# Rotary embedding of queries and keys: the cosine product moves to GpSimd, fed by a ScalarE copy of the projection bank

A Trainium2 kernel in raw Bass, reviewed for correctness before it was run.

## The reference

~~~python
import numpy as np
import jax
import jax.numpy as jnp
def _softmax(x, axis=-1):
    return jax.nn.softmax(x, axis=axis)
def _gelu(x):
    return jax.nn.gelu(x, approximate=True)
def _silu(x):
    return jax.nn.silu(x)
def _sigmoid(x):
    return jax.nn.sigmoid(x)
def _layernorm(x, axis=-1, eps=1e-05):
    m = jnp.mean(x, axis=axis, keepdims=True)
    v = jnp.var(x, axis=axis, keepdims=True)
    return (x - m) / jnp.sqrt(v + eps)
def _scatter_add(tgt, idx, src, axis=0):
    return tgt.at[idx].add(src)
def _segment_sum(src, seg, n):
    return jax.ops.segment_sum(src, seg, n)
kernel_name = 'mk_decoder_preln_d1_seqx_r4_bcca39'
def setup_inputs(seed: int=0):
    np.random.seed(seed)
    _w = jnp.asarray
    def _rec_inputs():
        import jax
        import jax.numpy as jnp
        _rk = jax.random.key(seed)
        x = 7.22e-05 + 1 * jax.random.normal(jax.random.fold_in(_rk, 1), (4, 512, 512), jnp.float32)
        _lenS = 512 - jax.random.randint(jax.random.fold_in(_rk, 7), (4,), 0, max(1, 512 // 4) + 1, jnp.int32)
        _lenS2 = 512 - jax.random.randint(jax.random.fold_in(_rk, 8), (4,), 0, max(1, 512 // 4) + 1, jnp.int32)
        _ctx_1024P = jax.random.normal(jax.random.fold_in(_rk, 11), (4, 16, 256), jnp.float32)
        _ctx_1024c = jax.random.dirichlet(jax.random.fold_in(_rk, 511), 0.3 * jnp.ones((16,), jnp.float32), (4, 512))
        _ctx_1024t = jnp.einsum('bsk,bkd->bsd', _ctx_1024c, _ctx_1024P)
        _ctx_1024t = _ctx_1024t * jax.lax.rsqrt(jnp.mean(jnp.square(_ctx_1024t)) + 1e-12) * 0.953939
        ctx_1024 = 2.81802e-05 + 1.00001 * (_ctx_1024t + 0.3 * jax.random.normal(jax.random.fold_in(_rk, 611), (4, 512, 256), jnp.float32))
        return (x, ctx_1024)
    x, ctx_1024 = _rec_inputs()
    def _L0_attn_setup():
        import jax, jax.numpy as jnp
        import numpy as np
        NUM_HEADS = 16
        ROPE_BASE = 10000.0
        def build_rope_cache(seq_len, n_elem):
            theta = 1.0 / ROPE_BASE ** (jnp.arange(0, n_elem, 2, dtype=jnp.float32) / n_elem)
            idx_theta = jnp.outer(jnp.arange(seq_len, dtype=jnp.float32), theta)
            return jnp.stack([jnp.cos(idx_theta), jnp.sin(idx_theta)], axis=-1)
        def apply_rope(x, rope):
            B, H, T, D = x.shape
            xt = x.transpose(0, 2, 1, 3)
            xs = xt.reshape(B, T, H, D // 2, 2)
            rc = rope[:T].reshape(1, T, 1, D // 2, 2)
            cos, sin = (rc[..., 0], rc[..., 1])
            x0, x1 = (xs[..., 0], xs[..., 1])
            out = jnp.stack([x0 * cos - x1 * sin, x1 * cos + x0 * sin], axis=-1)
            return out.reshape(B, T, H, D).transpose(0, 2, 1, 3)
        key = jax.random.key(seed)
        k1, k2, k3 = jax.random.split(key, 3)
        B, T, C = (2, 512, 512)
        x = jax.random.normal(k1, (B, T, C), dtype=jnp.float32)
        w_atten = jax.random.normal(k2, (3 * C, C), dtype=jnp.float32) * (1.0 / np.sqrt(C))
        w_proj = jax.random.normal(k3, (C, C), dtype=jnp.float32) * (1.0 / np.sqrt(C))
        return {'x': x, 'w_atten': w_atten, 'w_proj': w_proj}
    _L0_attn_all = _L0_attn_setup()
    _L0_attn_in = {k: v for k, v in _L0_attn_all.items() if k in ('w_atten', 'w_proj')}
    del _L0_attn_all
    def _L0_xattn_setup():
        import jax, jax.numpy as jnp
        import numpy as np
        key = jax.random.key(seed)
        ks = jax.random.split(key, 6)
        B, L, N, C, D = (8, 128, 512, 256, 128)
        return {'teacher_logits': jax.random.normal(ks[0], (B, L, N), dtype=jnp.float32), 'teacher_features': jax.random.normal(ks[1], (B, N, C), dtype=jnp.float32), 'Wq': jax.random.normal(ks[2], (D, C), dtype=jnp.float32) * (1.0 / np.sqrt(C)), 'bq': jnp.zeros((D,), dtype=jnp.float32), 'Wk': jax.random.normal(ks[3], (D, C), dtype=jnp.float32) * (1.0 / np.sqrt(C)), 'bk': jnp.zeros((D,), dtype=jnp.float32)}
    _L0_xattn_all = _L0_xattn_setup()
    _L0_xattn_in = {k: v for k, v in _L0_xattn_all.items() if k in ('Wq', 'bq', 'Wk', 'bk')}
    del _L0_xattn_all
    def _L0_ffn_setup():
        import jax, jax.numpy as jnp
        import numpy as np
        E = 8
        TOP_K = 2
        D = 512
        DE = 352
        DS = 704
        B, S = (2, 512)
        key = jax.random.key(seed)
        ks = jax.random.split(key, 8)
        std = 0.02
        return {'x': jax.random.normal(ks[0], (B, S, D), jnp.float32), 'W_router': jax.random.normal(ks[1], (D, E), jnp.float32) * std, 'We_gate': jax.random.normal(ks[2], (E, D, DE), jnp.float32) * std, 'We_up': jax.random.normal(ks[3], (E, D, DE), jnp.float32) * std, 'We_down': jax.random.normal(ks[4], (E, DE, D), jnp.float32) * std, 'Ws_gate': jax.random.normal(ks[5], (D, DS), jnp.float32) * std, 'Ws_up': jax.random.normal(ks[6], (D, DS), jnp.float32) * std, 'Ws_down': jax.random.normal(ks[7], (DS, D), jnp.float32) * std}
    _L0_ffn_all = _L0_ffn_setup()
    _L0_ffn_in = {k: v for k, v in _L0_ffn_all.items() if k in ('W_router', 'We_gate', 'We_up', 'We_down', 'Ws_gate', 'Ws_up', 'Ws_down')}
    del _L0_ffn_all
    return {'x': x, 'ctx_1024': ctx_1024, 'L0_attn_w_atten': _L0_attn_in['w_atten'], 'L0_attn_w_proj': _L0_attn_in['w_proj'], 'L0_xattn_Wq': _L0_xattn_in['Wq'], 'L0_xattn_bq': _L0_xattn_in['bq'], 'L0_xattn_Wk': _L0_xattn_in['Wk'], 'L0_xattn_bk': _L0_xattn_in['bk'], 'L0_ffn_W_router': _L0_ffn_in['W_router'], 'L0_ffn_We_gate': _L0_ffn_in['We_gate'], 'L0_ffn_We_up': _L0_ffn_in['We_up'], 'L0_ffn_We_down': _L0_ffn_in['We_down'], 'L0_ffn_Ws_gate': _L0_ffn_in['Ws_gate'], 'L0_ffn_Ws_up': _L0_ffn_in['Ws_up'], 'L0_ffn_Ws_down': _L0_ffn_in['Ws_down']}
def reference(x, ctx_1024, L0_attn_w_atten, L0_attn_w_proj, L0_xattn_Wq, L0_xattn_bq, L0_xattn_Wk, L0_xattn_bk, L0_ffn_W_router, L0_ffn_We_gate, L0_ffn_We_up, L0_ffn_We_down, L0_ffn_Ws_gate, L0_ffn_Ws_up, L0_ffn_Ws_down):
    import jax
    import jax.numpy as jnp
    def _L0_attn_ref(x, w_atten, w_proj):
        import jax, jax.numpy as jnp
        import numpy as np
        NUM_HEADS = 16
        ROPE_BASE = 10000.0
        def build_rope_cache(seq_len, n_elem):
            theta = 1.0 / ROPE_BASE ** (jnp.arange(0, n_elem, 2, dtype=jnp.float32) / n_elem)
            idx_theta = jnp.outer(jnp.arange(seq_len, dtype=jnp.float32), theta)
            return jnp.stack([jnp.cos(idx_theta), jnp.sin(idx_theta)], axis=-1)
        def apply_rope(x, rope):
            B, H, T, D = x.shape
            xt = x.transpose(0, 2, 1, 3)
            xs = xt.reshape(B, T, H, D // 2, 2)
            rc = rope[:T].reshape(1, T, 1, D // 2, 2)
            cos, sin = (rc[..., 0], rc[..., 1])
            x0, x1 = (xs[..., 0], xs[..., 1])
            out = jnp.stack([x0 * cos - x1 * sin, x1 * cos + x0 * sin], axis=-1)
            return out.reshape(B, T, H, D).transpose(0, 2, 1, 3)
        B, T, C = x.shape
        H = NUM_HEADS
        D = C // H
        qkv = x @ w_atten.T
        q, k, v = jnp.split(qkv, 3, axis=2)
        q = q.reshape(B, T, H, D).transpose(0, 2, 1, 3)
        k = k.reshape(B, T, H, D).transpose(0, 2, 1, 3)
        v = v.reshape(B, T, H, D).transpose(0, 2, 1, 3)
        rope = build_rope_cache(T, D)
        q = apply_rope(q, rope)
        k = apply_rope(k, rope)
        att = jnp.einsum('bhqd,bhkd->bhqk', q, k) * (1.0 / jnp.sqrt(jnp.float32(D)))
        causal = jnp.tril(jnp.ones((T, T), dtype=bool))
        att = jnp.where(causal[None, None], att, jnp.float32(-jnp.inf))
        att = jax.nn.softmax(att, axis=-1)
        y = jnp.einsum('bhqk,bhkd->bhqd', att, v)
        y = y.transpose(0, 2, 1, 3).reshape(B, T, C)
        return y @ w_proj.T
    def _L0_xattn_ref(teacher_logits, teacher_features, Wq, bq, Wk, bk):
        import jax, jax.numpy as jnp
        import numpy as np
        query = jnp.einsum('bnc,dc->bnd', teacher_features, Wq) + bq
        key = jnp.einsum('bnc,dc->bnd', teacher_features, Wk) + bk
        energy = jnp.einsum('bnd,bmd->bnm', query, key)
        attention = jax.nn.softmax(energy, axis=-1)
        x_m = jnp.einsum('bln,bmn->blm', teacher_logits, attention)
        return x_m
    def _L0_ffn_ref(x, W_router, We_gate, We_up, We_down, Ws_gate, Ws_up, Ws_down):
        import jax, jax.numpy as jnp
        import numpy as np
        E = 8
        TOP_K = 2
        D = 512
        DE = 352
        DS = 704
        B, S = (2, 512)
        b, s, d = x.shape
        shared = jax.nn.silu(x @ Ws_gate) * (x @ Ws_up) @ Ws_down
        scores = jax.nn.softmax(x @ W_router, axis=-1)
        topk_vals, topk_idx = jax.lax.top_k(scores, TOP_K)
        onehot = jax.nn.one_hot(topk_idx, E, dtype=x.dtype)
        combine = jnp.einsum('bsk,bske->bse', topk_vals, onehot)
        combine = combine.reshape(b * s, E)
        xf = x.reshape(b * s, d)
        h = jax.nn.silu(jnp.einsum('td,edh->eth', xf, We_gate)) * jnp.einsum('td,edh->eth', xf, We_up)
        y_all = jnp.einsum('eth,ehd->etd', h, We_down)
        routed = jnp.einsum('etd,te->td', y_all, combine)
        return routed.reshape(b, s, d) + shared
    x = x + _L0_attn_ref(_layernorm(x, axis=-1), L0_attn_w_atten, L0_attn_w_proj)
    x = x + _L0_xattn_ref(_layernorm(x, axis=-1), ctx_1024, L0_xattn_Wq, L0_xattn_bq, L0_xattn_Wk, L0_xattn_bk)
    x = x + _L0_ffn_ref(_layernorm(x, axis=-1), L0_ffn_W_router, L0_ffn_We_gate, L0_ffn_We_up, L0_ffn_We_down, L0_ffn_Ws_gate, L0_ffn_Ws_up, L0_ffn_Ws_down)
    return x
_drawn_inputs = setup_inputs
def setup_inputs(seed=0):
    import zlib
    import numpy as np
    out = dict(_drawn_inputs(seed))
    spreads = {'L0_xattn_bq': (0.0, 0.1), 'L0_xattn_bk': (0.0, 2.0)}
    factors = {'L0_ffn_W_router': 7.125,
     'L0_ffn_We_gate': 6.398,
     'L0_ffn_We_up': 6.244,
     'L0_ffn_We_down': 6.263,
     'L0_ffn_Ws_gate': 8.0,
     'L0_ffn_Ws_up': 8.0,
     'L0_ffn_Ws_down': 8.0}
    for name, (base, spread) in spreads.items():
        noise = np.random.default_rng([zlib.crc32(name.encode()), seed]).standard_normal(out[name].shape)
        drawn = base * np.exp(spread * noise) if base else spread * noise
        out[name] = jnp.asarray(drawn.astype(out[name].dtype))
    for name, factor in factors.items():
        out[name] = (out[name] * factor).astype(out[name].dtype)
    return out
~~~

## The kernel before

This version passed the check below.

Parts that the change does not touch are left out, as marked.

~~~python
from contextlib import ExitStack
import numpy as np
import concourse.bass as bass
from concourse import mybir
P = 128
F32 = mybir.dt.float32
F32R = mybir.dt.float32r
I32 = mybir.dt.int32
ALU = mybir.AluOpType
ACT = mybir.ActivationFunctionType
AX_X = mybir.AxisListType.X
BATCHES, TOKENS, DIM = 4, 512, 512
CTX = 256
HEADS, HDIM = 16, 32
EXPERTS, EDIM = 8, 352
SHARED = 2
SLOTS = EXPERTS + SHARED
TT = TOKENS // P
TILES = BATCHES * TT
CC = DIM // P
GROUPS = HEADS * HDIM // P
GH = P // HDIM
STEPS = GROUPS * TT
LEAST = 2
ROUTED_TILES = 2 * TILES + 2 * (EXPERTS - 2)
SLOT_COLS = ROUTED_TILES + 2
GU_SIZE, D_SIZE = SLOTS * 2 * DIM * EDIM, SLOTS * EDIM * DIM
EXP_LAG, INVERT_LAG, TURN_LAG, WEIGH_LAG = 1, 2, 3, 4
HCHUNKS = [(f * P, min(P, EDIM - f * P)) for f in range((EDIM + P - 1) // P)]
NF = len(HCHUNKS)
EPS = 1e-5
SCALE = float(HDIM) ** -0.5
MASKED = -1e30
LOWEST = -3e38
def build(nc, x, ctxT, waT, wpT, wqT, wkT, bq, bk, wr, we, cosT, sinT, out):
    with ExitStack() as stack:
        def sb(name, shape, dt=F32):
            return stack.enter_context(nc.sbuf_tensor(name, shape, dt))
        def sem(name):
            return stack.enter_context(nc.semaphore(name))
# ... lines 41 to 46 left out
        xn3_d = nc.dram_tensor("xn3_d", [BATCHES * TOKENS, DIM], F32).ap()
        y_d = nc.dram_tensor("y_d", [ROUTED_TILES * P, DIM], F32).ap()
        attention = stack.enter_context(ExitStack())
        def sb(name, shape, dt=F32):
            return attention.enter_context(nc.sbuf_tensor(name, shape, dt))
# ... lines 52 to 99 left out
        def sb(name, shape, dt=F32):
            return stack.enter_context(nc.sbuf_tensor(name, shape, dt))
# ... lines 102 to 132 left out
        G_BANK, U_BANK, HT_BANK, Y_BANK, COUNT_BANK = 0, 1, 2, 5, 7
# ... lines 134 to 160 left out
        ps = stack.enter_context(nc.psum_tensor("ps", [P, 8, 512], F32))
        S_BANK, T_BANK, O_BANK, QK_BANK, X_BANK = 0, 2, 4, 5, 6
        PROJ_BANKS = (S_BANK, S_BANK + 1, X_BANK, X_BANK + 1)
        NEXT_BANK = QK_BANK
        V_BANKS = (O_BANK, T_BANK, T_BANK + 1, O_BANK)
        VALUES = {3 * t + at: (t, chunks) for t in range(TT) for at, chunks in enumerate(((0, 1), (2,), (3,)))}
        VALUE_COPIES = {3 * t + 3: t for t in range(TT)}
        QK_PLACES = {0: (0, (0, 1)), 1: (0, (2, 3)), 3: (1, (0, 1)), 4: (1, (2, 3))}
        ROPE_PLACES = {2: (0, (0,)), 4: (0, (1,)), 5: (1, (0,)), 7: (1, (1,))}
        CTX_QK = {1: 0, 2: 1}
        LN2_TURNS = {4: (0,), 5: (1,), 7: (2,), 8: (3,)}
        ENERGIES = {10: (0,), 11: (1,), 20: (2,), 21: (3,)}
        E_MAX, E_EXP, E_DIVIDE, E_TURN, E_COPY = 1, 2, 4, 5, 7
        MIXES = {28 + TT * t + c: (t, c) for t in range(TT) for c in range(TT)}
        MIX_ADDS = {28 + TT * t + TT: (t,) for t in range(TT)}
# ... lines 176 to 180 left out
        ROUTES = {56 + t: t for t in range(TT)}
        ROUTE, END_ROUTE = 64, 60
        CROSS_PLACES = END_ROUTE + 2
        NEXT_STATS = {22: (0, 1), 23: (2, 3)}
        NEXT_VARIANCE = 24
        NEXT_SCALES = {26: 0, 27: 1, 29: 2, 30: 3}
        NEXT_TURNS = {40: 0, 42: 1, 44: 2, 46: 3}
        NEXT_QK = 48
        PROJECTIONS = {64 + (GROUPS - 1) * t + g: (t, g) for t in range(TT) for g in range(GROUPS - 1)}
        SPLIT_PLACES = (56, 60, 64, 68, 72, 76)
        CONSTS, LANE_PART = 7, 4
        SHARED_PLACES = 1 + 3 * TILES
        NEXT_SPLIT = 15
        ROUTE_PLACE = CROSS_PLACES // 2 - 1
        BOTH_PLACE, COUNT_PLACE, SUM_PLACE, EXPERT_PLACE, ROW_PLACE, SLOT_PLACE = 33, 34, 35, 36, 37, 38
        COLUMN_PLACES = (39, 40)
        LANE_PLACES = (39, 40, 41, 41, 42, 42, 43, 43)
        TABLE_PLACE = 44
        LAG, STORE_LAG = 2, 5
# ... lines 200 to 203 left out
        def next_ln(b):
            return 1 if isinstance(b, int) and b == 0 else b * 3
        def third_ln(b, last):
            return b * 3 if last else b * 3 + 1
        def route_place(p):
            return END_ROUTE if isinstance(p, int) and p == BATCHES - 1 else ROUTE
        END_LN = 3 * BATCHES - 2
        INVERSE_COLS = [slice(TOKENS - P, TOKENS)] * (TT - 1) + [slice(TOKENS - 2 * P, TOKENS - P)]
        def turned_inverses(r):
            n = r - TURN_LAG
            return ([n - 1] if 0 < n <= STEPS and n % TT == 0 else []) + ([n] if 0 <= n < STEPS and n % TT < TT - 1 else [])
        def queries_keys(place, b, last, table):
            group, at = divmod(place, STEPS)
            if at in table and group + 1 < GROUPS:
                yield (b, group + 1) + table[at]
            if place - NEXT_QK in table and not last:
                yield (b + 1, 0) + table[place - NEXT_QK]
        x_loaded = sem("x_loaded")
        wa_loaded = sem("wa_loaded")
        tables_loaded = sem("tables_loaded")
        w_loaded = sem("w_loaded")
        ctx_loaded = sem("ctx_loaded")
        consts = sem("consts")
        zeroed = sem("zeroed")
        ln_stats = sem("ln_stats")
        ln_var = sem("ln_var")
        ln_rstd = sem("ln_rstd")
        ln_xn = sem("ln_xn")
        ln_tr = sem("ln_tr")
        ln_xnT = sem("ln_xnT")
        v_mm = sem("v_mm")
        v_done = sem("v_done")
        qk_mm = sem("qk_mm")
        qk_used = sem("qk_used")
        rope_link = sem("rope_link")
        rope_sine = sem("rope_sine")
        rope_done = sem("rope_done")
        stacked = sem("stacked")
        s_mm = sem("s_mm")
        s_masked = sem("s_masked")
        nb_done = sem("nb_done")
        exp_done = sem("exp_done")
        rsum_done = sem("rsum_done")
        inverted = sem("inverted")
        inverse_mm = sem("inverse_mm")
        inverse_done = sem("inverse_done")
        pT_mm = sem("pT_mm")
        pT_done = sem("pT_done")
        pv_mm = sem("pv_mm")
        yT_done = sem("yT_done")
        proj_mm = sem("proj_mm")
        proj_added = sem("proj_added")
# ... lines 256 to 284 left out
        table_mm = sem("table_mm")
        table_made = sem("table_made")
        cur_copied = sem("cur_copied")
        y_stored = sem("y_stored")
        y_all = sem("y_all")
        y_cleared = sem("y_cleared")
        pick_loaded = [sem("pick_loaded0"), sem("pick_loaded1")]
        acc_link = sem("acc_link")
        stored = sem("stored")
        waited = sem("waited")
        def pass_wait(eng):
            eng.nop().then_inc(waited, 1)
        W_LOADS = 7
        STACK = 2 * 3 * 16
        ROUTER_LINKS = 19
        ROPE_LINKS = 4
        def weight_chunks(gu, d):
            return ([gu[:, i:i + 2, :] for i in range(0, 2 * CC, 2)] +
                    [d[:, 0:NF - 1, :], d[0:HCHUNKS[-1][1], NF - 1, :]])
        WC = CC + 2
        RAW = 3 * 16
        def block_range(eng, e):
            lo = eng.value_load(first_i[0:1, bass.ds(e, 1)], min_val=0, max_val=ROUTED_TILES - LEAST)
            hi = eng.value_load(first_i[0:1, bass.ds(e + 1, 1)], min_val=LEAST, max_val=ROUTED_TILES)
            return lo, hi
        x_v = x.rearrange("(b t p) d -> b p t d", p=P, t=TT)
        out_v = out.rearrange("(t p) d -> p t d", p=P)
        xn3_v = xn3_d.rearrange("(t p) d -> p t d", p=P)
        ctx_v = ctxT.rearrange("b (c p) n -> p (b c) n", p=P)
        NCTX = CTX // P
        block = stack.enter_context(nc.Block())
        @block.sync
        def _(sp):
# ... lines 318 to 321 left out
            def stack_heads(b, g):
                for i, (stacks, parts) in enumerate(((qs, (rope_b, rope_b, rope_a)), (ks, (rope_b, rope_a, rope_b)))):
                    sp.wait_ge(rope_done, b * (2 * GROUPS) + (2 * g + i + 1))
                    for j, part in enumerate(parts):
                        sp.dma_start(stacks[j * HDIM:(j + 1) * HDIM, g % 2, :, :].bitcast(F32),
                                     part[i][:]).then_inc(stacked, 16)
            def store_xn3(p, ln):
                sp.wait_ge(ln_xn, ln * TT + TT)
                sp.dma_start(xn3_v[:, bass.ds(p * TT, TT), :], xn[:]).then_inc(xn3_stored, 16)
            loads = [(wa_loaded, [(wa_sb[:], waT.rearrange("(c p) n -> p c n", p=P))]),
                     (tables_loaded, [(cos_sb[:], cosT), (sin_sb[:], sinT)]),
                     (w_loaded, [(wp_sb[:], wpT.rearrange("(c p) n -> p c n", p=P)),
                                 (wq_sb[:], wqT.rearrange("(c p) n -> p c n", p=P)),
# ... lines 335 to 345 left out
            def load_weights(s):
                if not isinstance(s, int) or s:
                    sp.wait_ge(lo_made, s * WC)
                f0, fn = HCHUNKS[-1]
# ... lines 350 to 373 left out
            BEFORE_LAST = 9
            load_context(BATCHES - 1)
            sp.wait_ge(yT_done, BATCHES * GROUPS)
            load_tokens(0)
            load_weights(1)
# ... lines 379 to 403 left out
            sp.wait_ge(y_stored, total * 16 + 16)
            sp.nop().then_inc(y_all, 1)
            for j in range(TILES + 3, 2 * TILES + STORE_LAG):
                if j < 2 * TILES:
# ... lines 408 to 414 left out
            sp.wait_ge(stored, 16 * TILES)
        @block.gpsimd
        def _(pool):
            nc.gpsimd.memset(ident[:], 0.0).then_inc(zeroed, 1)
            nc.gpsimd.memset(mask[:], 0.0).then_inc(zeroed, 1)
            nc.gpsimd.memset(power[:], -0.5).then_inc(zeroed, 1)
            pool.wait_ge(zeroed, 3)
            nc.gpsimd.affine_select(out=ident[:], in_=ident[:], compare_op=ALU.not_equal, fill=1.0, base=0,
                                    pattern=[[-1, P]], channel_multiplier=1).then_inc(consts, 1)
            diag = mask[:, TOKENS - P:TOKENS]
            nc.gpsimd.affine_select(out=diag, in_=diag, compare_op=ALU.is_ge, fill=MASKED, base=0,
                                    pattern=[[-1, P]], channel_multiplier=1).then_inc(consts, 1)
            nc.gpsimd.iota(iota8[:], pattern=[[0, TT], [1, EXPERTS]], base=0, channel_multiplier=0,
                           allow_small_or_imprecise_dtypes=True).then_inc(consts, 1)
            def root(ln):
                pool.wait_ge(ln_var, ln + 1)
                nc.gpsimd.tensor_tensor(rstd[:], veps[:], power[:], ALU.pow).then_inc(ln_rstd, 1)
            def rotate(b, g):
                for i in range(2):
                    e = b * (2 * GROUPS) + (2 * g + i)
                    low, high = rope_a[i], rope_b[i]
                    pool.wait_ge(rope_link, e * ROPE_LINKS + 1)
                    nc.gpsimd.tensor_tensor(low[:], low[:], sin_sb[:], ALU.mult).then_inc(rope_sine, 1)
                    pool.wait_ge(rope_link, e * ROPE_LINKS + 4)
                    nc.gpsimd.tensor_tensor(low[:].bitcast(F32R), low[:], high[:], ALU.subtract).then_inc(rope_done, 1)
            def beside(b, last=False):
                if not isinstance(b, int) or b:
                    root(second_ln(b))
                rotate(b, 1)
                rotate(b, 2)
                if not last:
                    root(next_ln(b))
                rotate(b, 3)
                if not isinstance(b, int) or b:
                    root(third_ln(b, last))
                if not last:
                    rotate(b + 1, 0)
            root(0)
            pool.wait_ge(tables_loaded, 32)
            rotate(0, 0)
            beside(0)
            with pool.Fori(1, BATCHES - 1) as b:
                beside(b)
            beside(BATCHES - 1, last=True)
            root(BATCHES * 3 - 2)
            root(BATCHES * 3 - 1)
            pool.wait_ge(r_link, BATCHES * ROUTER_LINKS)
            pool.wait_ge(xn3_stored, 16 * BATCHES + 1)
            nc.gpsimd.iota(lanes[:], pattern=[[1, P]], base=0, channel_multiplier=0,
                           allow_small_or_imprecise_dtypes=True).then_inc(consts_b, 1)
            nc.gpsimd.iota(columns[:], pattern=[[1, SLOT_COLS]], base=0, channel_multiplier=0,
                           allow_small_or_imprecise_dtypes=True).then_inc(consts_b, 1)
            nc.gpsimd.memset(tri[:], 1.0).then_inc(zeroed, 1)
            nc.gpsimd.memset(ones[:], 1.0).then_inc(consts_b, 1)
            nc.gpsimd.memset(zero_row[:], 0.0).then_inc(consts_b, 1)
            nc.gpsimd.iota(tok[:], pattern=[[P, TILES]], base=0, channel_multiplier=1,
                           allow_small_or_imprecise_dtypes=True).then_inc(consts_b, 1)
            nc.gpsimd.iota(steps[:], pattern=[[0, EXPERTS], [P, TILES - LEAST]], base=LEAST * P, channel_multiplier=0,
                           allow_small_or_imprecise_dtypes=True).then_inc(consts_b, 1)
            pool.wait_ge(zeroed, 4)
            nc.gpsimd.affine_select(out=tri[:], in_=tri[:], compare_op=ALU.is_ge, fill=0.0, base=-1,
                                    pattern=[[1, P]], channel_multiplier=-1).then_inc(consts_b, 1)
            for k in range(2):
                part = in_column[:, k * TILES:(k + 1) * TILES, :]
                pool.wait_ge(columns_marked, k + 1)
                nc.gpsimd.tensor_tensor(part, part.bitcast(F32), tok[:].unsqueeze(2).to_broadcast([P, TILES, SLOT_COLS]),
                                        ALU.mult).then_inc(columns_made, 1)
            pool.wait_ge(table_made, 1)
            def gather(j):
                nc.gpsimd.tensor_copy(table_cur[:], table[:, bass.ds(j, 1)]).then_inc(cur_copied, 1)
                pool.wait_ge(cur_copied, j + 1)
                pass_wait(pool)
                pool.indirect_dma_start(out=routed.x[:], out_offset=None, in_=xn3_d,
                                        in_offset=bass.IndirectOffsetOnAxis(ap=table_cur[:, 0:1], axis=0))\
                    .then_inc(routed.x_loaded, 16)
            gather(0)
            total = pool.value_load(first_i[0:1, EXPERTS:EXPERTS + 1], min_val=EXPERTS * LEAST, max_val=ROUTED_TILES)
            with pool.Fori(0, total) as j:
                pool.wait_ge(routed.x_turned, j + 1)
                pass_wait(pool)
                gather(j + 1)
            pool.wait_ge(y_all, 1)
            for t in range(TILES):
                if t >= 2:
                    pool.wait_ge(acc_link, 2 * (t - 1))
                for k in range(2):
                    pool.indirect_dma_start(out=picked[:, t % 2, k, :], out_offset=None, in_=y_d,
                                            in_offset=bass.IndirectOffsetOnAxis(ap=slot_i[:, k, t:t + 1], axis=0))\
                        .then_inc(pick_loaded[t % 2], 16)
        @block.scalar
        def _(act):
            def copy_turned(dst, ln, tiles, banks=(X_BANK, X_BANK + 1)):
                for t in tiles:
                    act.wait_ge(ln_tr, ln * TT + t + 1)
                    nc.scalar.copy(dst[:, :, t * P:(t + 1) * P],
                                   ps[:, banks[t % 2], :].rearrange("p (c n) -> p c n", c=CC)).then_inc(ln_xnT, 1)
            def exponentials(b, n, h):
                w = (n % TT + 1) * P
                if h == 0:
                    act.wait_ge(nb_done, b * STEPS + n + 1)
                pr = probs[n % TT][:, h, 0:w]
                nc.scalar.activation(pr, pr, ACT.Exp, bias=nb[:, n % 2, h:h + 1], scale=SCALE,
                                     accum_out=sums[:, n % 2, h:h + 1]).then_inc(exp_done, 1)
            def copy_probsT(b, n, h):
                w = (n % TT + 1) * P
                if n >= 2 and h == 0:
                    act.wait_ge(pv_mm, b * STEPS + n - 1)
                act.wait_ge(pT_mm, b * HEADS * TT + GH * n + h + 1)
                nc.scalar.copy(probsT[n % 2][:, h, 0:w], ps[:, T_BANK + h % 2, 0:w]).then_inc(pT_done, 1)
            def copy_inverse(b, n):
                g, i = divmod(n, TT)
                if n == 0 and (not isinstance(b, int) or b):
                    act.wait_ge(proj_mm, b * TT)
                act.wait_ge(inverse_mm, b * STEPS + n + 1)
                nc.scalar.copy(yT[:, g, i * P:(i + 1) * P], ps[:, T_BANK, INVERSE_COLS[i]])\
                    .then_inc(inverse_done, 1)
            def cross(p, ln2, ln3, place):
                if place - 1 in CTX_QK:
                    i = CTX_QK[place - 1]
                    act.wait_ge(qk2_mm, p * 2 + i + 1)
                    nc.scalar.activation((q2, k2)[i][:], ps[:, X_BANK + i, :], ACT.Identity, bias=bias_sb[:, i:i + 1],
                                         scale=1.0).then_inc(qk2_done, 1)
                copy_turned(xn_xT, ln2, LN2_TURNS.get(place - 1, ()))
                for t in ENERGIES.get(place - E_EXP, ()):
                    act.wait_ge(e_nb, p * TT + t + 1)
                    nc.scalar.activation(att[:, t % 2, :], ps[:, X_BANK + t % 2, :], ACT.Exp, bias=a_nb[:, t:t + 1],
                                         scale=1.0, accum_out=a_sums[:, t:t + 1]).then_inc(e_exp, 1)
                for t in ENERGIES.get(place - E_COPY, ()):
                    act.wait_ge(aT_mm, p * TT + t + 1)
                    nc.scalar.copy(attT[:, :, t * P:(t + 1) * P],
                                   ps[:, X_BANK + t % 2, :].rearrange("p (c n) -> p c n", c=TT)).then_inc(aT_done, 1)
                copy_turned(xn_xT, ln3, LN3_TURNS.get(place - 1, ()))
                if place == route_place(p):
                    act.wait_ge(r_shift, p + 1)
                    nc.scalar.activation(r_sc[:], r_t[:], ACT.Exp).then_inc(r_exp, 1)
            def high_part(n, buf, i):
                src, dst = weight_chunks(gu_raw, d_raw)[i], weight_chunks(gu_hi[buf], d_hi[buf])[i]
                nc.scalar.copy(dst, src).then_inc(hi_made, 1)
            def copy_values(b, place):
                if place in VALUE_COPIES:
                    t = VALUE_COPIES[place]
                    act.wait_ge(v_mm, b * TT + t + 1)
                    nc.scalar.copy(v_sb[:, t, :], ps[:, V_BANKS[t], :]).then_inc(v_done, 1)
            def attend(b, p, last=False):
                if p is None:
                    for place in range(STEPS):
                        copy_values(b, place)
                for r in range(STEPS + WEIGH_LAG):
                    for h in range(GH):
                        if 0 <= r - EXP_LAG < STEPS:
                            exponentials(b, r - EXP_LAG, h)
                        if 0 <= r - TURN_LAG < STEPS:
                            copy_probsT(b, r - TURN_LAG, h)
                        if h == 0:
                            for n in turned_inverses(r):
                                copy_inverse(b, n)
                        place = GH * r + h
                        if p is not None:
                            copy_values(b, place)
                        if p is not None:
                            cross(p, second_ln(b), third_ln(b, last), place)
                        if place - 1 in NEXT_TURNS and not last:
                            act.wait_ge(qk_mm, b * (2 * GROUPS) + 2 * GROUPS)
                            copy_turned(xnT, next_ln(b), (NEXT_TURNS[place - 1],), (NEXT_BANK, NEXT_BANK))
                        if place in SPLIT_PLACES and last:
                            if place == SPLIT_PLACES[0]:
                                act.wait_ge(raw_loaded, RAW)
                                act.wait_ge(stacked, BATCHES * GROUPS * STACK)
                            high_part(0, 0, SPLIT_PLACES.index(place))
            copy_turned(xnT, 0, range(TT))
            attend(0, None)
            act.wait_ge(w_loaded, 16 * W_LOADS)
            with act.Fori(1, BATCHES - 1) as b:
                attend(b, b - 1)
            attend(BATCHES - 1, BATCHES - 2, last=True)
            def split(n, buf):
                act.wait_ge(raw_loaded, n * RAW + RAW)
                for i in range(WC):
                    high_part(n, buf, i)
            def turn(path, j):
                act.wait_ge(path.x_turned, j + 1)
                nc.scalar.copy(path.xT_hi[:], ps[:, path.xT_bank, :].rearrange("p (c n) -> p c n", c=CC))\
                    .then_inc(path.xT_hi_done, 1)
            def silu(path, j):
                act.wait_ge(path.gu_mm, j + 1)
                nc.scalar.activation(sg[:], ps[:, G_BANK, 0:EDIM], ACT.Silu).then_inc(path.sg_done, 1)
            def hidden_high(path, j):
                act.wait_ge(path.hT_mm, j + 1)
                nc.scalar.copy(h_hi[:], ps[:, HT_BANK, 0:NF * P].rearrange("p (f n) -> p f n", f=NF))\
                    .then_inc(path.h_hi_done, 1)
            def put_routed(j):
                act.wait_ge(routed.y_mm, j + 1)
                act.wait_ge(y_stored, j * 16 + 16)
                nc.scalar.copy(y_sb[:], ps[:, Y_BANK, :]).then_inc(routed.y_out, 1)
            turn(shared, 0)
            for place in range(SHARED_PLACES):
# ... lines 611 to 620 left out
                if place - NEXT_SPLIT in range(WC):
                    if place == NEXT_SPLIT:
                        act.wait_ge(raw_loaded, 2 * RAW)
                    high_part(1, 1, place - NEXT_SPLIT)
            hidden_high(shared, TILES - 1)
            act.wait_ge(slots_ready, 2)
            for e in range(EXPERTS):
                lo, hi = block_range(act, e)
                if e == 0:
                    lo = 0
# ... lines 631 to 635 left out
                if e == 0:
                    act.wait_ge(shared.y_mm, TILES)
                split(e + 2, e % 2)
                with act.Fori(lo + 1, hi) as j:
                    silu(routed, j)
                    turn(routed, j + 1)
                    put_routed(j - 1)
                    hidden_high(routed, j)
            for j in range(TILES, 2 * TILES):
# ... lines 645 to 647 left out
                if j == TILES:
                    total = act.value_load(first_i[0:1, EXPERTS:EXPERTS + 1], min_val=EXPERTS * LEAST, max_val=ROUTED_TILES)
                    put_routed(total - 1)
                hidden_high(shared, j)
        @block.tensor
        def _(pe):
            pe.wait_ge(consts, 3)
            def turn_tile(ln, t, src, bank):
                for c in range(CC):
                    last = nc.tensor.transpose(ps[:, bank, c * P:(c + 1) * P], src[:, t, c * P:(c + 1) * P], ident[:])
                last.then_inc(ln_tr, 1)
            def turn_ln(ln, tiles, src, free):
                for t in tiles:
                    pe.wait_ge(ln_xn, ln * TT + t + 1)
                    if t < 2:
                        pe.wait_ge(free[t][0], free[t][1])
                    else:
                        pe.wait_ge(ln_xnT, ln * TT + t - 1)
                    turn_tile(ln, t, src, X_BANK + t % 2)
            def turn_next(b, t):
                ln = next_ln(b)
                pe.wait_ge(ln_xn, ln * TT + t + 1)
                if t == 0:
                    pe.wait_ge(qk_used, b * (2 * GROUPS) + 2 * GROUPS)
                else:
                    pe.wait_ge(ln_xnT, ln * TT + t)
                turn_tile(ln, t, xn1, NEXT_BANK)
            def project_qk(b, g, i, chunks):
                e = 2 * g + i
                if chunks[0] == 0 and (not isinstance(b, int) or b or e):
                    pe.wait_ge(qk_used, b * (2 * GROUPS) + e)
                for c in chunks:
                    col = i * DIM + g * P
                    last = nc.tensor.matmul(ps[:, QK_BANK, :], wa_sb[:, c, col:col + P], xnT[:, c, :],
                                            start=(c == 0), stop=(c == CC - 1))
                if CC - 1 in chunks:
                    last.then_inc(qk_mm, 1)
            def scores(b, n, h):
                g, i = divmod(n, TT)
                w = max((i + 1) * P, 2 * P)
                if h == 0:
                    pe.wait_ge(stacked, b * (GROUPS * STACK) + (g + 1) * STACK)
                if n or h >= 2:
                    pe.wait_ge(s_masked, b * HEADS * TT + GH * n + h - 1)
                nc.tensor.matmul(ps[:, S_BANK + h % 2, 0:w], qs[:, g % 2, h, i * P:(i + 1) * P],
                                 ks[:, g % 2, h, 0:w],
                                 start=True, stop=True).then_inc(s_mm, 1)
            def turn_probs(b, n, h):
                pe.wait_ge(exp_done, b * HEADS * TT + GH * n + h + 1)
                if n or h >= 2:
                    pe.wait_ge(pT_done, b * HEADS * TT + GH * n + h - 1)
                if h == 2:
# ... lines 700 to 710 left out
            def weigh(b, n, j):
                g, i = divmod(n, TT)
                if j == 0:
                    pe.wait_ge(pT_done, b * HEADS * TT + GH * n + GH)
                    if i == 0 and g >= 1:
                        pe.wait_ge(yT_done, b * GROUPS + g)
                for h in range(GH):
                    last = nc.tensor.matmul(ps[h * HDIM:(h + 1) * HDIM, O_BANK, i * P:(i + 1) * P],
# ... lines 719 to 723 left out
            def project_out(b, t, g):
                out_mm = nc.tensor.matmul(ps[:, PROJ_BANKS[t], :], yT[:, g, t * P:(t + 1) * P], wp_sb[:, g, :],
                                          start=(g == 0), stop=(g == GROUPS - 1))
                if g == GROUPS - 1:
                    out_mm.then_inc(proj_mm, 1)
            def project_last(p):
                pe.wait_ge(yT_done, p * GROUPS + GROUPS)
                for t in range(TT):
                    project_out(p, t, GROUPS - 1)
# ... lines 733 to 786 left out
            def attend(b, p, last=False):
# ... lines 788 to 794 left out
                for r in range(STEPS + WEIGH_LAG):
# ... lines 796 to 801 left out
                    for h in range(GH):
# ... lines 803 to 814 left out
                        if place in PROJECTIONS:
                            t, g = PROJECTIONS[place]
                            if g == 0 and t == 0:
                                if p is None:
                                    pe.wait_ge(w_loaded, 16 * W_LOADS)
                                pe.wait_ge(s_masked, b * (HEADS * TT) + HEADS * TT)
                                pe.wait_ge(yT_done, b * GROUPS + (GROUPS - 1))
                            if g == 0 and t == 2 and p is not None:
                                pe.wait_ge(r_shift, p + 1)
# ... lines 824 to 946 left out
        def _(dve):
            dve.nop().then_inc(xn3_stored, 1)
            dve.wait_ge(x_loaded, 16)
            dve.wait_ge(consts, 3)
# ... lines 951 to 961 left out
            def scale(dst, b, ln, t):
                if t == 0:
                    if not isinstance(ln, int) or ln:
                        dve.wait_ge(ln_tr, ln * TT)
                    dve.wait_ge(ln_rstd, ln + 1)
                nc.vector.tensor_scalar(dst[:, t, :], acc[:, bass.ds(b * TT + t, 1), :]
                                        .rearrange("p o d -> p (o d)"), mv[:, t, 0:1], rstd[:, t:t + 1],
                                        ALU.subtract, ALU.mult).then_inc(ln_xn, 1)
            swap = [i ^ GH for i in range(32)]
            def rope(b, g, i, steps):
                e = 2 * g + i
                links = b * (2 * GROUPS * ROPE_LINKS) + e * ROPE_LINKS
                raw, low, high = ps[:, QK_BANK, :], rope_a[i], rope_b[i]
                if 0 in steps:
                    if not isinstance(b, int) or b or g:
                        dve.wait_ge(stacked, b * (GROUPS * STACK) + g * STACK)
                    dve.wait_ge(qk_mm, b * (2 * GROUPS) + e + 1)
                    pass_wait(dve)
                    nc.vector.stream_shuffle(low[:], raw, swap).then_inc(rope_link, 1)
                    nc.vector.tensor_tensor(high[:], raw, cos_sb[:], ALU.mult).then_inc(rope_link, 1)
                    dve.wait_ge(rope_link, links + 2)
                    dve.nop().then_inc(qk_used, 1)
                if 1 in steps:
                    dve.wait_ge(rope_sine, b * (2 * GROUPS) + (e + 1))
                    nc.vector.tensor_tensor(low[:], low[:], high[:], ALU.add).then_inc(rope_link, 1)
                    dve.wait_ge(rope_link, links + 3)
                    nc.vector.tensor_copy(high[:].bitcast(F32R), low[:]).then_inc(rope_link, 1)
            def mask_and_max(b, n, h):
                i = n % TT
                w = (i + 1) * P
                dve.wait_ge(s_mm, b * HEADS * TT + GH * n + h + 1)
                if n >= WEIGH_LAG:
                    dve.wait_ge(pT_mm, b * HEADS * TT + GH * (n - WEIGH_LAG) + h + 1)
                pass_wait(dve)
                nc.vector.tensor_tensor_reduce(probs[n % TT][:, h, 0:w], ps[:, S_BANK + h % 2, 0:w],
                                               mask[:, TOKENS - w:], 1.0, LOWEST, ALU.add, ALU.max,
                                               mx[:, n % 2, h:h + 1]).then_inc(s_masked, 1)
                if h == GH - 1:
                    dve.wait_ge(s_masked, b * HEADS * TT + GH * n + GH)
                    nc.vector.tensor_scalar(nb[:, n % 2, :], mx[:, n % 2, :], -SCALE, None, ALU.mult).then_inc(nb_done, 1)
            def invert(b, n):
                dve.wait_ge(exp_done, b * HEADS * TT + GH * n + GH)
                if not isinstance(b, int) or b or n >= TT:
                    dve.wait_ge(inverse_mm, b * STEPS + n - TT + 1)
                pass_wait(dve)
# ... lines 1007 to 1010 left out
            def normalise(b, g):
                dve.wait_ge(pv_mm, b * STEPS + g * TT + TT)
                dve.wait_ge(inverse_done, b * STEPS + g * TT + TT)
                pass_wait(dve)
                nc.vector.tensor_tensor(yT[:, g, :], ps[:, O_BANK, :], yT[:, g, :], ALU.mult)\
                    .then_inc(yT_done, 1)
            def add_to_residual(b, t, bank, ready, added):
# ... lines 1018 to 1061 left out
            def cross(p, ln2, ln3, place):
# ... lines 1063 to 1073 left out
                for t in ENERGIES.get(place - E_DIVIDE, ()):
# ... lines 1075 to 1077 left out
                    nc.vector.tensor_scalar(att[:, t % 2, :], att[:, t % 2, :], a_rsum[:, t:t + 1], None,
                                            ALU.mult).then_inc(a_ready, 1)
                for t in MIX_ADDS.get(place, ()):
                    add_to_residual(p, t, X_BANK + t % 2, xm_mm, xm_added)
# ... lines 1082 to 1091 left out
            def low_part(n, buf, i):
                dve.wait_ge(hi_made, n * WC + (i + 1))
                src, high, dst = (weight_chunks(gu, d)[i] for gu, d in
                                  ((gu_raw, d_raw), (gu_hi[buf], d_hi[buf]), (gu_lo[buf], d_lo[buf])))
                nc.vector.tensor_tensor(dst, src, high.bitcast(F32), ALU.subtract).then_inc(lo_made, 1)
            def attend(b, p, last=False):
                if p is not None:
# ... lines 1099 to 1136 left out
            for path in (shared, routed):
                dve.nop().then_inc(path.y_out, 1)
            dve.nop().then_inc(y_stored, 16)
            after_projection(BATCHES - 1, END_LN)
            count = [0]
# ... lines 1142 to 1202 left out
            def gate_by_up(path, j):
                dve.wait_ge(path.sg_done, j + 1)
                nc.vector.tensor_tensor(hidden[:, 0:EDIM], sg[:], ps[:, U_BANK, 0:EDIM], ALU.mult).then_inc(path.h_done, 1)
            def hidden_low(path, j):
                dve.wait_ge(path.h_hi_done, j + 1)
# ... lines 1208 to 1215 left out
            def add_picked(t):
# ... lines 1217 to 1221 left out
                for k in range(2):
                    nc.vector.scalar_tensor_tensor(
                        out=acc[:, t, :], in0=picked[:, t % 2, k, :], scalar=weight[:, k, t:t + 1], in1=acc[:, t, :],
                        op0=ALU.mult, op1=ALU.add).then_inc(acc_link, 1)
                    if k == 0 or t == TILES - 1:
                        dve.wait_ge(acc_link, 2 * t + k + 1)
# ... lines 1228 to 1303 left out
def rope_tables():
# ... lines 1305 to 1307 left out
    sign = np.tile(np.array([-1.0, 1.0], np.float32), HDIM // 2)
# ... lines 1309 to 1315 left out
def kernel(**inputs):
# ... lines 1317 to 1337 left out
    args = [nc.dram_tensor(k, v.shape, mybir.dt.from_np(v.dtype), kind="ExternalInput").ap() for k, v in arrays.items()]
    out = nc.dram_tensor("out", (BATCHES * TOKENS, DIM), F32, kind="ExternalOutput").ap()
# ... lines 1340 to 1343 left out
~~~

## The change

The change takes work off VectorE, which used to read each query or key projection from PSUM twice: once for the pair swap and once for the cosine product. ScalarE now copies the raw projection into `rope_b[i]`, VectorE only shuffles it into `rope_a[i]`, and GpSimd does both the sine and the cosine product in SBUF. The old `qk_used` splits into `qk_shuffled` and `rope_copied`, and TensorE waits on both before it reuses the bank. `rope_cosine` tells VectorE that the sum may start, and `ROPE_LINKS` drops to 3.

~~~diff
--- before.py
+++ after.py
@@ -233,11 +233,13 @@
         ln_xnT = sem("ln_xnT")
         v_mm = sem("v_mm")
         v_done = sem("v_done")
         qk_mm = sem("qk_mm")
-        qk_used = sem("qk_used")
+        qk_shuffled = sem("qk_shuffled")
         rope_link = sem("rope_link")
+        rope_copied = sem("rope_copied")
         rope_sine = sem("rope_sine")
+        rope_cosine = sem("rope_cosine")
         rope_done = sem("rope_done")
         stacked = sem("stacked")
         s_mm = sem("s_mm")
         s_masked = sem("s_masked")
@@ -296,9 +298,9 @@
             eng.nop().then_inc(waited, 1)
         W_LOADS = 7
         STACK = 2 * 3 * 16
         ROUTER_LINKS = 19
-        ROPE_LINKS = 4
+        ROPE_LINKS = 3
         def weight_chunks(gu, d):
             return ([gu[:, i:i + 2, :] for i in range(0, 2 * CC, 2)] +
                     [d[:, 0:NF - 1, :], d[0:HCHUNKS[-1][1], NF - 1, :]])
         WC = CC + 2
@@ -434,9 +436,11 @@
                     e = b * (2 * GROUPS) + (2 * g + i)
                     low, high = rope_a[i], rope_b[i]
                     pool.wait_ge(rope_link, e * ROPE_LINKS + 1)
                     nc.gpsimd.tensor_tensor(low[:], low[:], sin_sb[:], ALU.mult).then_inc(rope_sine, 1)
-                    pool.wait_ge(rope_link, e * ROPE_LINKS + 4)
+                    pool.wait_ge(rope_copied, e + 1)
+                    nc.gpsimd.tensor_tensor(high[:], high[:], cos_sb[:], ALU.mult).then_inc(rope_cosine, 1)
+                    pool.wait_ge(rope_link, e * ROPE_LINKS + 3)
                     nc.gpsimd.tensor_tensor(low[:].bitcast(F32R), low[:], high[:], ALU.subtract).then_inc(rope_done, 1)
             def beside(b, last=False):
                 if not isinstance(b, int) or b:
                     root(second_ln(b))
@@ -527,8 +531,14 @@
                     act.wait_ge(proj_mm, b * TT)
                 act.wait_ge(inverse_mm, b * STEPS + n + 1)
                 nc.scalar.copy(yT[:, g, i * P:(i + 1) * P], ps[:, T_BANK, INVERSE_COLS[i]])\
                     .then_inc(inverse_done, 1)
+            def copy_raw(b, g, i):
+                e = 2 * g + i
+                if not isinstance(b, int) or b or g:
+                    act.wait_ge(stacked, b * (GROUPS * STACK) + g * STACK)
+                act.wait_ge(qk_mm, b * (2 * GROUPS) + e + 1)
+                nc.scalar.copy(rope_b[i][:], ps[:, QK_BANK, :]).then_inc(rope_copied, 1)
             def cross(p, ln2, ln3, place):
                 if place - 1 in CTX_QK:
                     i = CTX_QK[place - 1]
                     act.wait_ge(qk2_mm, p * 2 + i + 1)
@@ -568,8 +578,11 @@
                         if h == 0:
                             for n in turned_inverses(r):
                                 copy_inverse(b, n)
                         place = GH * r + h
+                        for b_raw, g, i, steps in queries_keys(place, b, last, ROPE_PLACES):
+                            if 0 in steps:
+                                copy_raw(b_raw, g, i)
                         if p is not None:
                             copy_values(b, place)
                         if p is not None:
                             cross(p, second_ln(b), third_ln(b, last), place)
@@ -581,8 +594,10 @@
                                 act.wait_ge(raw_loaded, RAW)
                                 act.wait_ge(stacked, BATCHES * GROUPS * STACK)
                             high_part(0, 0, SPLIT_PLACES.index(place))
             copy_turned(xnT, 0, range(TT))
+            for i in range(2):
+                copy_raw(0, 0, i)
             attend(0, None)
             act.wait_ge(w_loaded, 16 * W_LOADS)
             with act.Fori(1, BATCHES - 1) as b:
                 attend(b, b - 1)
@@ -667,16 +682,18 @@
             def turn_next(b, t):
                 ln = next_ln(b)
                 pe.wait_ge(ln_xn, ln * TT + t + 1)
                 if t == 0:
-                    pe.wait_ge(qk_used, b * (2 * GROUPS) + 2 * GROUPS)
+                    pe.wait_ge(qk_shuffled, b * (2 * GROUPS) + 2 * GROUPS)
+                    pe.wait_ge(rope_copied, b * (2 * GROUPS) + 2 * GROUPS)
                 else:
                     pe.wait_ge(ln_xnT, ln * TT + t)
                 turn_tile(ln, t, xn1, NEXT_BANK)
             def project_qk(b, g, i, chunks):
                 e = 2 * g + i
                 if chunks[0] == 0 and (not isinstance(b, int) or b or e):
-                    pe.wait_ge(qk_used, b * (2 * GROUPS) + e)
+                    pe.wait_ge(qk_shuffled, b * (2 * GROUPS) + e)
+                    pe.wait_ge(rope_copied, b * (2 * GROUPS) + e)
                 for c in chunks:
                     col = i * DIM + g * P
                     last = nc.tensor.matmul(ps[:, QK_BANK, :], wa_sb[:, c, col:col + P], xnT[:, c, :],
                                             start=(c == 0), stop=(c == CC - 1))
@@ -977,15 +994,15 @@
                         dve.wait_ge(stacked, b * (GROUPS * STACK) + g * STACK)
                     dve.wait_ge(qk_mm, b * (2 * GROUPS) + e + 1)
                     pass_wait(dve)
                     nc.vector.stream_shuffle(low[:], raw, swap).then_inc(rope_link, 1)
-                    nc.vector.tensor_tensor(high[:], raw, cos_sb[:], ALU.mult).then_inc(rope_link, 1)
-                    dve.wait_ge(rope_link, links + 2)
-                    dve.nop().then_inc(qk_used, 1)
+                    dve.wait_ge(rope_link, links + 1)
+                    dve.nop().then_inc(qk_shuffled, 1)
                 if 1 in steps:
                     dve.wait_ge(rope_sine, b * (2 * GROUPS) + (e + 1))
+                    dve.wait_ge(rope_cosine, b * (2 * GROUPS) + (e + 1))
                     nc.vector.tensor_tensor(low[:], low[:], high[:], ALU.add).then_inc(rope_link, 1)
-                    dve.wait_ge(rope_link, links + 3)
+                    dve.wait_ge(rope_link, links + 2)
                     nc.vector.tensor_copy(high[:].bitcast(F32R), low[:]).then_inc(rope_link, 1)
             def mask_and_max(b, n, h):
                 i = n % TT
                 w = (i + 1) * P
~~~

## The check

The check is the build for the chip, then a run in the instruction-level simulator with its race detector on. The run must end, and the outputs must be finite and agree with the reference within bounds. The ways it can end:

A. it passes
B. a data race: two accesses to the same memory (SBUF, PSUM or DRAM) that nothing orders, a PSUM bank conflict among them
C. a semaphore race: a wait that different increments can meet, or an increment or clear that is not ordered with a wait and can change what the wait sees
D. deadlock or hang: instructions wait on each other for ever, whether the build finds the cycle, the simulator stops, or the run times out
E. NaN or inf turns up in an output or on the way
F. wrong values: finite, but they differ from the reference by more than the check allows
G. a read of memory that was never written or still holds another tile's data, or an access out of bounds
H. the build refuses the kernel: no space, an operand or instruction that the hardware rules do not allow, or a check of the builder such as low-precision accumulation
I. the chip stops the program with an error

## The review, before the run

**PSUM `QK_BANK` (least trusted).** PE writes the bank and signals `qk_mm`. Two engines now read it.
- VectorE waits `dve.wait_ge(qk_mm, b * (2 * GROUPS) + e + 1)` and runs `stream_shuffle(low[:], raw, swap)`.
- ScalarE waits `act.wait_ge(qk_mm, b * (2 * GROUPS) + e + 1)` and runs `nc.scalar.copy(rope_b[i][:], ps[:, QK_BANK, :])`.

Both have the same threshold, the same 128 partitions and the same 512 columns. `copy_raw` does not wait for `qk_shuffled` or `rope_link`, and `rope` does not wait for `rope_copied` before the shuffle. Nothing orders the two reads.

At start-up, ScalarE has finished `copy_turned(xnT, 0, ...)` and VectorE has only `rope` to do, so both are released by `qk_mm` = 1. The pairing recurs for all 32 projections.

The Trainium skill's "PSUM — Partial Sum Buffer" page says two different engines may not access one bank and quadrant at once. It includes a ScalarE read against a VectorE read, which raises a collision and mostly returns wrong data. Before the change VectorE was the only reader of a projection in this bank. Elsewhere in the visible code the two engines are chained (`e_nb` before the energy exponential) or use separate banks (`G_BANK`, `U_BANK`). The doubt is whether the checker counts a read against a read as a bank conflict.

**Bank reuse.** `project_qk` waits for `qk_shuffled` and `rope_copied` at `b*8+e`. `turn_next` waits for both at `b*8+8`. PE writes are ordered after both readers. Safe.

**`rope_b[i]`.** The order is ScalarE copy, GpSimd cosine product (`rope_copied, e + 1`), VectorE sum (`rope_cosine`), VectorE rounded copy, GpSimd subtract (`rope_link, e*3+3`), then the stacking DMAs. The next ScalarE copy waits for `stacked` at `b*384 + g*96`, where 96 is six DMAs of 16. That is the full count, and those DMAs follow `rope_done`. Safe.

**`rope_a[i]`.** The order is shuffle, sine product (`e*3+1`), sum (`rope_sine`), subtract (`e*3+3`). The next shuffle waits for `stacked`. Safe.

**Counts.**
- `rope_link` takes three increments per projection: shuffle 1, sum 2, rounded copy 3. The waits `links + 1`, `links + 2`, `e*3+1` and `e*3+3` match.
- `rope_copied` takes 2 at the start, 8 in each of three `attend` calls and 6 in the last: 2 + 24 + 6 = 32 = 4 × 8. `rope_cosine` is also 32.
- Each of these semaphores has a single producing engine, so no wait can be met by a foreign increment.

**Deadlock.** ScalarE now waits for each projection inside its place loop. PE projects at offsets 0, 1 and 3, 4, and `copy_raw` runs at 2 and 5. PE at offset 3 needs only ScalarE and VectorE at offset 2. The `stacked` threshold at offset 2 is the one that group's `scores` already needed.

For the next batch, projections are at 48, 49, 51 and 52 and copies at 50 and 53. `turn_next` at 40 needs the copy made at 37. No cycle is visible.

At start-up, the two `copy_raw(0, 0, i)` precede the value copies. This is safe if PE projects queries and keys before values that need `v_done`; that order is in a part not shown.

**Initialisation and numerics.** GpSimd waits `tables_loaded, 32` before it reads `cos_sb`. `rope_b` is written before it is read. The arithmetic stays fp32, and the high and low split is unchanged.

**Build.** GpSimd touches only SBUF. Two waits before a ScalarE copy already occur in `copy_probsT`. Two more semaphores are no strain. Every visible `qk_used` is replaced.

Chances: A 37, B 53, C 2, D 4, E 0.5, F 1, G 0.5, H 1.5, I 0.5.

Forecast: B.

## The result

The version failed with a data race.

~~~text
PsumBankConflict: PSUM bank conflict (core 0): DVE READ(ps) and the earlier Activation READ(ps) both use PSUM bank 5, partitions 0-31, and nothing orders them: the earlier instruction is Activation instruction #5 and engine DVE is only synchronized with Activation instructions through #4. Two engines may not access one 2048-byte PSUM bank within the same 32-partition quadrant at the same time, reads included and whether or not their bytes overlap (here partitions 0-127 on Activation and 0-127 on DVE): the bank is one single-ported RAM per partition and the hardware does not arbitrate. On trn2 the NEFF runs to completion and NRT reports TRAINIUM_NC_ERROR_TYPE_PSUM_COLLISION (NRT_EXEC_COMPLETED_WITH_ERR, code 1004), a colliding read can return corrupted data and a colliding Activation or DVE write is mostly dropped; measured for every pairing of a PE write, an Activation read or write and a DVE read or write in one block, clean across quadrants and across banks. Order the two with a semaphore wait, or put them on different banks. (neuron-cc's scheduler fences such pairs, in a pass concourse does not run; Tile serializes the accesses to each PSUM bank.)
Prior Instruction I-909 : ACT TensorCopy wait:S[qk_mm]>=1 out=[dt.float32@rope_b0_set:[[512, 128], [1, 512]]] in=[dt.float32@ps_set+2560:[[4096, 128], [1, 512]]]  update:S[rope_copied]++1
Current Instruction I-8500 : DVE StreamShuffle out=[dt.float32@rope_a0_set:[[512, 128], [1, 512]]] in=[dt.float32@ps_set+2560:[[4096, 128], [1, 512]]] mask=(4, 5, 6, 7, 0, 1, 2, 3, 12, 13, 14, 15, 8, 9, 10, 11, 20, 21, 22, 23, 16, 17, 18, 19, 28, 29, 30, 31, 24, 25, 26, 27)  update:S[rope_link]++1
~~~

## The repair

A later version passed the same check. Against the failing version:

~~~diff
--- before.py
+++ after.py
@@ -228,19 +228,18 @@
         ln_stats = sem("ln_stats")
         ln_var = sem("ln_var")
         ln_rstd = sem("ln_rstd")
         ln_xn = sem("ln_xn")
         ln_tr = sem("ln_tr")
         ln_xnT = sem("ln_xnT")
         v_mm = sem("v_mm")
         v_done = sem("v_done")
         qk_mm = sem("qk_mm")
-        qk_shuffled = sem("qk_shuffled")
         rope_link = sem("rope_link")
         rope_copied = sem("rope_copied")
         rope_sine = sem("rope_sine")
         rope_cosine = sem("rope_cosine")
         rope_done = sem("rope_done")
         stacked = sem("stacked")
         s_mm = sem("s_mm")
         s_masked = sem("s_masked")
         nb_done = sem("nb_done")
@@ -431,19 +430,18 @@
             def root(ln):
                 pool.wait_ge(ln_var, ln + 1)
                 nc.gpsimd.tensor_tensor(rstd[:], veps[:], power[:], ALU.pow).then_inc(ln_rstd, 1)
             def rotate(b, g):
                 for i in range(2):
                     e = b * (2 * GROUPS) + (2 * g + i)
                     low, high = rope_a[i], rope_b[i]
                     pool.wait_ge(rope_link, e * ROPE_LINKS + 1)
                     nc.gpsimd.tensor_tensor(low[:], low[:], sin_sb[:], ALU.mult).then_inc(rope_sine, 1)
-                    pool.wait_ge(rope_copied, e + 1)
                     nc.gpsimd.tensor_tensor(high[:], high[:], cos_sb[:], ALU.mult).then_inc(rope_cosine, 1)
                     pool.wait_ge(rope_link, e * ROPE_LINKS + 3)
                     nc.gpsimd.tensor_tensor(low[:].bitcast(F32R), low[:], high[:], ALU.subtract).then_inc(rope_done, 1)
             def beside(b, last=False):
                 if not isinstance(b, int) or b:
                     root(second_ln(b))
                 rotate(b, 1)
                 rotate(b, 2)
                 if not last:
@@ -677,27 +675,25 @@
                     if t < 2:
                         pe.wait_ge(free[t][0], free[t][1])
                     else:
                         pe.wait_ge(ln_xnT, ln * TT + t - 1)
                     turn_tile(ln, t, src, X_BANK + t % 2)
             def turn_next(b, t):
                 ln = next_ln(b)
                 pe.wait_ge(ln_xn, ln * TT + t + 1)
                 if t == 0:
-                    pe.wait_ge(qk_shuffled, b * (2 * GROUPS) + 2 * GROUPS)
                     pe.wait_ge(rope_copied, b * (2 * GROUPS) + 2 * GROUPS)
                 else:
                     pe.wait_ge(ln_xnT, ln * TT + t)
                 turn_tile(ln, t, xn1, NEXT_BANK)
             def project_qk(b, g, i, chunks):
                 e = 2 * g + i
                 if chunks[0] == 0 and (not isinstance(b, int) or b or e):
-                    pe.wait_ge(qk_shuffled, b * (2 * GROUPS) + e)
                     pe.wait_ge(rope_copied, b * (2 * GROUPS) + e)
                 for c in chunks:
                     col = i * DIM + g * P
                     last = nc.tensor.matmul(ps[:, QK_BANK, :], wa_sb[:, c, col:col + P], xnT[:, c, :],
                                             start=(c == 0), stop=(c == CC - 1))
                 if CC - 1 in chunks:
                     last.then_inc(qk_mm, 1)
             def scores(b, n, h):
                 g, i = divmod(n, TT)
@@ -982,27 +978,25 @@
                         dve.wait_ge(ln_tr, ln * TT)
                     dve.wait_ge(ln_rstd, ln + 1)
                 nc.vector.tensor_scalar(dst[:, t, :], acc[:, bass.ds(b * TT + t, 1), :]
                                         .rearrange("p o d -> p (o d)"), mv[:, t, 0:1], rstd[:, t:t + 1],
                                         ALU.subtract, ALU.mult).then_inc(ln_xn, 1)
             swap = [i ^ GH for i in range(32)]
             def rope(b, g, i, steps):
                 e = 2 * g + i
                 links = b * (2 * GROUPS * ROPE_LINKS) + e * ROPE_LINKS
-                raw, low, high = ps[:, QK_BANK, :], rope_a[i], rope_b[i]
+                low, high = rope_a[i], rope_b[i]
                 if 0 in steps:
                     if not isinstance(b, int) or b or g:
                         dve.wait_ge(stacked, b * (GROUPS * STACK) + g * STACK)
-                    dve.wait_ge(qk_mm, b * (2 * GROUPS) + e + 1)
+                    dve.wait_ge(rope_copied, b * (2 * GROUPS) + e + 1)
                     pass_wait(dve)
-                    nc.vector.stream_shuffle(low[:], raw, swap).then_inc(rope_link, 1)
-                    dve.wait_ge(rope_link, links + 1)
-                    dve.nop().then_inc(qk_shuffled, 1)
+                    nc.vector.stream_shuffle(low[:], high[:], swap).then_inc(rope_link, 1)
                 if 1 in steps:
                     dve.wait_ge(rope_sine, b * (2 * GROUPS) + (e + 1))
                     dve.wait_ge(rope_cosine, b * (2 * GROUPS) + (e + 1))
                     nc.vector.tensor_tensor(low[:], low[:], high[:], ALU.add).then_inc(rope_link, 1)
                     dve.wait_ge(rope_link, links + 2)
                     nc.vector.tensor_copy(high[:].bitcast(F32R), low[:]).then_inc(rope_link, 1)
             def mask_and_max(b, n, h):
                 i = n % TT
                 w = (i + 1) * P
~~~

## Which parts matter

Each of these was run through the same check:

- the repair without its part at lines 237 to 237 (from `qk_shuffled = sem("qk_shuffled")`) of the failing version: passed the check
- the repair without its part at lines 440 to 440 (from `pool.wait_ge(rope_copied, e + 1)`) of the failing version: passed the check
- the repair without its part at lines 991 to 991 (from `raw, low, high = ps[:, QK_BANK, :], rope_a[i], rope_b[i]`) of the failing version: passed the check
- only the part of the repair at lines 995 to 999 (from `dve.wait_ge(qk_mm, b * (2 * GROUPS) + e + 1)`) of the failing version: deadlocked ("DeadlockException: Deadlock detected! / simulate(): machine quiescent with 22 timeline(s) still parked — deadlock: /   core 0 I-2982: parked on SemWait { wait: SyncWait { sync_type: semaphore, id: 140, ant_name: Some("qk_shuffled"), wait_mode: sem_ge_imm, wait_value: Some(1), wait_reg: None }, receive_overhead_ns: 12 }")
- only the part of the repair at lines 440 to 440 (from `pool.wait_ge(rope_copied, e + 1)`) of the failing version: failed with a data race, as before
- only the part of the repair at lines 686 to 686 (from `pe.wait_ge(qk_shuffled, b * (2 * GROUPS) + 2 * GROUPS)`) of the failing version: failed with a data race, as before

## Why

The fault is two readers of one PSUM bank with no edge between them. The projection lands in `QK_BANK`, which is 5. The tool prints both inputs as `ps_set+2560`, and 5 × 512 is 2560.

ScalarE reads the bank in `nc.scalar.copy(rope_b[i][:], ps[:, QK_BANK, :])`. VectorE reads it in `nc.vector.stream_shuffle(low[:], raw, swap)`, with `raw` set to `ps[:, QK_BANK, :]`. For group 0 of batch 0 each waits only for `qk_mm` at `b * (2 * GROUPS) + e + 1`; otherwise both also wait for the same count of `stacked`, which does not order one against the other. Neither waits for the other, so one matmul increment releases both.

The message can be counted out. `copy_turned(xnT, 0, range(TT))` issues four ScalarE copies, and `copy_raw(0, 0, 0)` is the fifth. That fits "Activation instruction #5", the wait `S[qk_mm]>=1` and the output `rope_b0`. VectorE is synchronized only through #4. The likely chain is that the transposed activations reach PE by `ln_xnT` and VectorE by `qk_mm`, but PE's start-up code is left out. The shuffle writes `rope_a0` and must be that of projection 0. The next one to write `rope_a0` (g = 1, i = 0) waits for `stacked`. Those DMAs follow `rope_done`, whose GpSimd chain has already waited for `rope_copied`.

The core of the repair is lines 995 to 999. VectorE now waits for `rope_copied` at e + 1 and shuffles from `high[:]`, the SBUF copy. ScalarE becomes the only reader of a projection in the bank. This is a cure: the second PSUM access is gone, and the new SBUF read is ordered after the copy that fills it.

That part also drops the only increment of `qk_shuffled`, so PE's waits on it must go too. Run alone, it deadlocked with an instruction parked on `qk_shuffled` at value 1. By the thresholds this is PE at the head of `project_qk(0, 0, 1)`, where e is 1. No instruction is left to increment the semaphore, so there is no holder to catch up. The wait in `turn_next` (line 686) asks for 8 at b = 0 and would never be met either. Removing it alone left the race as before. The whole repair minus only that removal was not run.

The remaining PE waits on `rope_copied` cover the reuse of the bank by the next projection or by `turn_next`, because the ScalarE copy is now the last access to that projection before PE writes again.

The other parts do not bear on the race:
- The declaration of `qk_shuffled` and the name `raw` are tidying. The repair passed without either edit.
- The GpSimd wait `pool.wait_ge(rope_copied, e + 1)` becomes redundant, since the shuffle counted by `rope_link` has itself waited for the copy. The repair passed with that wait kept, and removing it alone left the race.

GpSimd overwrites `high` in place with the cosine product, and the shuffle now reads `high`. The existing wait `pool.wait_ge(rope_link, e * ROPE_LINKS + 1)` stands before both products and orders that reuse.

A smaller repair would keep the PSUM read and add a VectorE wait on `rope_copied` before the shuffle (not run).

The check stopped at the first pair. Whether later projections would also be reported is not settled. The two thresholds match on every trip, but VectorE's `attend` is left out and might order some of them by other means.

## On a chip

It can do harm on a chip: the Trainium skill's "PSUM — Partial Sum Buffer" page reports that a ScalarE read overlapping a VectorE read on one bank and quadrant raises `PSUM_COLLISION` (status 1004), and that colliding readers mostly get wrong data. Here one `qk_mm` increment releases both 128-partition reads, so overlap is likely, though no chip run of this kernel is shown.

## The review in hindsight

The review named the cause and chose the right letter. The deciding step was to set the two waits on `qk_mm` side by side and see the same threshold, and then to look for any wait from one reader to the other: "`copy_raw` does not wait for `qk_shuffled` or `rope_link`, and `rope` does not wait for `rope_copied` before the shuffle."

Two statements went further than the visible code. "VectorE has only `rope` to do" at start-up and "The pairing recurs for all 32 projections" depend on VectorE's start-up code and `attend`, most of which is left out. The result confirms the first projection only. The forecast did not need either statement.

The stated doubt, whether a read against a read counts, held A at 37. The page the review had cited already includes reads against reads, so B deserved more weight.

## What to carry to other kernels

When work on a PSUM tile is split between ScalarE and VectorE, list every reader of the bank as well as its writer. Two readers on different engines released by the same matmul semaphore are not ordered by it, and if nothing else orders them the checker rejects the pair in one bank and quadrant even when both only read. Either chain the second reader behind the first, or let one engine copy the bank to SBUF and give the other the copy behind a wait on it, as the passing version does. When a reader leaves the bank and its release increment goes with it, a wait left on that semaphore can park the writer for ever; when removing such a wait, check that the writer still waits for every reader that remains.
